# Token scoring, ranking and scatter folded into the unit plan, with normalisation moved to the Scalar engine and scratch buffers widened

A Trainium2 kernel in raw Bass, reviewed for correctness before it was run.

## The reference

~~~python
import numpy as np
import jax
import jax.numpy as jnp
def _softmax(x, axis=-1):
    return jax.nn.softmax(x, axis=axis)
def _gelu(x):
    return jax.nn.gelu(x, approximate=True)
def _silu(x):
    return jax.nn.silu(x)
def _sigmoid(x):
    return jax.nn.sigmoid(x)
def _layernorm(x, axis=-1, eps=1e-05):
    m = jnp.mean(x, axis=axis, keepdims=True)
    v = jnp.var(x, axis=axis, keepdims=True)
    return (x - m) / jnp.sqrt(v + eps)
def _scatter_add(tgt, idx, src, axis=0):
    return tgt.at[idx].add(src)
def _segment_sum(src, seg, n):
    return jax.ops.segment_sum(src, seg, n)
kernel_name = 'mk_audio_tower_d1_tok_audfeat768_r4_2f3e78'
def setup_inputs(seed: int=0):
    np.random.seed(seed)
    _w = jnp.asarray
    def _rec_inputs():
        import jax
        import jax.numpy as jnp
        _rk = jax.random.key(seed)
        x = -0.000183583 + 0.999963 * jax.random.normal(jax.random.fold_in(_rk, 1), (4, 750, 192), jnp.float32)
        return x
    x = _rec_inputs()
    def _L0_tok_setup():
        import jax, jax.numpy as jnp
        import numpy as np
        KEEP_RATIO = 0.7
        LN_EPS = 1e-05
        key = jax.random.key(seed)
        k1, k2 = jax.random.split(key)
        B, N, D = (16, 2048, 192)
        x = jax.random.normal(k1, (B, N, D), dtype=jnp.float32)
        gamma = jnp.ones((D,), dtype=jnp.float32)
        beta = jnp.zeros((D,), dtype=jnp.float32)
        w = jax.random.normal(k2, (D,), dtype=jnp.float32) * (1.0 / np.sqrt(D))
        b = jnp.zeros((1,), dtype=jnp.float32)
        return {'x': x, 'gamma': gamma, 'beta': beta, 'w': w, 'b': b}
    _L0_tok_all = _L0_tok_setup()
    _L0_tok_in = {k: v for k, v in _L0_tok_all.items() if k in ('gamma', 'beta', 'w', 'b')}
    del _L0_tok_all
    def _L0_attn_setup():
        import math
        import jax, jax.numpy as jnp
        import numpy as np
        D_MODEL = 192
        N_HEAD = 12
        HEAD_DIM = D_MODEL // N_HEAD
        ROPE_BASE = 10000.0
        EPS = 1e-06
        def rotary_cache(seq_len, head_dim, base=ROPE_BASE):
            half = head_dim // 2
            freq = 1.0 / base ** (jnp.arange(half, dtype=jnp.float32) / half)
            freqs = jnp.arange(seq_len, dtype=jnp.float32)[:, None] * freq[None, :]
            return (jnp.cos(freqs), jnp.sin(freqs))
        def apply_rope(x, cos, sin):
            cos = cos.astype(x.dtype)
            sin = sin.astype(x.dtype)
            x1 = x[..., ::2]
            x2 = x[..., 1::2]
            out = jnp.stack((x1 * cos - x2 * sin, x1 * sin + x2 * cos), axis=-1)
            return out.reshape(x.shape)
        key = jax.random.key(seed)
        kx, kq, kk, kv, kp = jax.random.split(key, 5)
        B, S, D = (2, 512, D_MODEL)
        x = jax.random.normal(kx, (B, S, D), dtype=jnp.float32)
        scale = 0.02
        Wq = jax.random.normal(kq, (D, D), dtype=jnp.float32) * scale
        Wk = jax.random.normal(kk, (D, D), dtype=jnp.float32) * scale
        Wv = jax.random.normal(kv, (D, D), dtype=jnp.float32) * scale
        Wproj = jax.random.normal(kp, (D, D), dtype=jnp.float32) * scale
        return {'x': x, 'Wq': Wq, 'Wk': Wk, 'Wv': Wv, 'Wproj': Wproj}
    _L0_attn_all = _L0_attn_setup()
    _L0_attn_in = {k: v for k, v in _L0_attn_all.items() if k in ('Wq', 'Wk', 'Wv', 'Wproj')}
    del _L0_attn_all
    def _L0_ffn_setup():
        import jax, jax.numpy as jnp
        import numpy as np
        B, T, DM, DF, E, K = (4, 256, 192, 768, 8, 2)
        key = jax.random.key(seed)
        k0, k1, k2, k3 = jax.random.split(key, 4)
        x = jax.random.normal(k0, (B, T, DM), jnp.float32)
        Wg = jax.random.normal(k1, (DM, E), jnp.float32) * 0.02
        W1 = jax.random.normal(k2, (E, DM, DF), jnp.float32) * 0.02
        b1 = jnp.zeros((E, DF), jnp.float32)
        W2 = jax.random.normal(k3, (E, DF, DM), jnp.float32) * 0.02
        b2 = jnp.zeros((E, DM), jnp.float32)
        return {'x': x, 'Wg': Wg, 'W1': W1, 'b1': b1, 'W2': W2, 'b2': b2}
    _L0_ffn_all = _L0_ffn_setup()
    _L0_ffn_in = {k: v for k, v in _L0_ffn_all.items() if k in ('Wg', 'W1', 'b1', 'W2', 'b2')}
    del _L0_ffn_all
    return {'x': x, 'L0_tok_gamma': _L0_tok_in['gamma'], 'L0_tok_beta': _L0_tok_in['beta'], 'L0_tok_w': _L0_tok_in['w'], 'L0_tok_b': _L0_tok_in['b'], 'L0_attn_Wq': _L0_attn_in['Wq'], 'L0_attn_Wk': _L0_attn_in['Wk'], 'L0_attn_Wv': _L0_attn_in['Wv'], 'L0_attn_Wproj': _L0_attn_in['Wproj'], 'L0_ffn_Wg': _L0_ffn_in['Wg'], 'L0_ffn_W1': _L0_ffn_in['W1'], 'L0_ffn_b1': _L0_ffn_in['b1'], 'L0_ffn_W2': _L0_ffn_in['W2'], 'L0_ffn_b2': _L0_ffn_in['b2']}
def reference(x, L0_tok_gamma, L0_tok_beta, L0_tok_w, L0_tok_b, L0_attn_Wq, L0_attn_Wk, L0_attn_Wv, L0_attn_Wproj, L0_ffn_Wg, L0_ffn_W1, L0_ffn_b1, L0_ffn_W2, L0_ffn_b2):
    import jax
    import jax.numpy as jnp
    def _L0_tok_ref(x, gamma, beta, w, b):
        import jax, jax.numpy as jnp
        import numpy as np
        KEEP_RATIO = 0.7
        LN_EPS = 1e-05
        B, N, D = x.shape
        mu = jnp.mean(x, axis=-1, keepdims=True)
        var = jnp.mean(jnp.square(x - mu), axis=-1, keepdims=True)
        xn = (x - mu) * jax.lax.rsqrt(var + LN_EPS) * gamma + beta
        scores = jnp.einsum('bnd,d->bn', xn, w) + b[0]
        k = int(N * KEEP_RATIO)
        _, idx = jax.lax.top_k(scores, k)
        x_kept = jnp.take_along_axis(x, idx[..., None], axis=1)
        return x_kept
    def _L0_attn_ref(x, Wq, Wk, Wv, Wproj):
        import math
        import jax, jax.numpy as jnp
        import numpy as np
        D_MODEL = 192
        N_HEAD = 12
        HEAD_DIM = D_MODEL // N_HEAD
        ROPE_BASE = 10000.0
        EPS = 1e-06
        def rotary_cache(seq_len, head_dim, base=ROPE_BASE):
            half = head_dim // 2
            freq = 1.0 / base ** (jnp.arange(half, dtype=jnp.float32) / half)
            freqs = jnp.arange(seq_len, dtype=jnp.float32)[:, None] * freq[None, :]
            return (jnp.cos(freqs), jnp.sin(freqs))
        def apply_rope(x, cos, sin):
            cos = cos.astype(x.dtype)
            sin = sin.astype(x.dtype)
            x1 = x[..., ::2]
            x2 = x[..., 1::2]
            out = jnp.stack((x1 * cos - x2 * sin, x1 * sin + x2 * cos), axis=-1)
            return out.reshape(x.shape)
        B, S, D = x.shape
        H, hd = (N_HEAD, HEAD_DIM)
        def heads(W):
            return (x @ W.T).reshape(B, S, H, hd).transpose(0, 2, 1, 3)
        q, k, v = (heads(Wq), heads(Wk), heads(Wv))
        cos, sin = rotary_cache(S, hd)
        cos = cos[None, None]
        sin = sin[None, None]
        q = apply_rope(q, cos, sin)
        k = apply_rope(k, cos, sin)
        scores = jnp.einsum('bhsd,bhtd->bhst', q.astype(jnp.float32), k.astype(jnp.float32))
        scores = scores / math.sqrt(hd)
        weights = jax.lax.erf(scores) + 1.0
        mask = jnp.tril(jnp.ones((S, S), dtype=bool))[None, None]
        weights = jnp.where(mask, weights, 0.0)
        denom = jnp.maximum(weights.sum(axis=-1, keepdims=True), EPS)
        y = jnp.einsum('bhst,bhtd->bhsd', weights, v.astype(jnp.float32)) / denom
        y = y.astype(v.dtype)
        y = y.transpose(0, 2, 1, 3).reshape(B, S, D)
        return y @ Wproj.T
    def _L0_ffn_ref(x, Wg, W1, b1, W2, b2):
        import jax, jax.numpy as jnp
        import numpy as np
        B, T, DM, DF, E, K = (4, 256, 192, 768, 8, 2)
        m = x.shape[-1]
        xs = x.reshape(-1, m)
        S = xs.shape[0]
        n_exp = W1.shape[0]
        logits = xs @ Wg
        probs = jax.nn.softmax(logits, axis=-1)
        topv, topi = jax.lax.top_k(probs, K)
        cw = topv / jnp.sum(topv, axis=-1, keepdims=True)
        combine_weights = cw.T
        eid_flat = topi.T.reshape(-1)
        dispatch_mask = jnp.argsort(eid_flat)
        e_sorted = eid_flat[dispatch_mask]
        dispatched = xs[dispatch_mask % S]
        expert_outputs = jnp.zeros_like(dispatched)
        for e in range(n_exp):
            sel = (e_sorted == e)[:, None].astype(dispatched.dtype)
            h = jax.nn.relu(dispatched @ W1[e] + b1[e])
            expert_outputs = expert_outputs + sel * (h @ W2[e] + b2[e])
        rerouted = jnp.zeros((S * K, m), expert_outputs.dtype).at[dispatch_mask].set(expert_outputs)
        rerouted = rerouted.reshape(K, S, m)
        combined = jnp.einsum('ks,ksm->sm', combine_weights, rerouted)
        return combined.reshape(x.shape).astype(x.dtype)
    h = _L0_tok_ref(x, L0_tok_gamma, L0_tok_beta, L0_tok_w, L0_tok_b)
    h = h + _L0_attn_ref(_layernorm(h, axis=-1), L0_attn_Wq, L0_attn_Wk, L0_attn_Wv, L0_attn_Wproj)
    h = h + _L0_ffn_ref(_layernorm(h, axis=-1), L0_ffn_Wg, L0_ffn_W1, L0_ffn_b1, L0_ffn_W2, L0_ffn_b2)
    return h
_drawn_inputs = setup_inputs
def setup_inputs(seed=0):
    import zlib
    import numpy as np
    out = dict(_drawn_inputs(seed))
    spreads = {'L0_tok_gamma': (1.0, 0.2),
     'L0_tok_beta': (0.0, 0.1),
     'L0_ffn_b1': (0.0, 0.298),
     'L0_ffn_b2': (0.0, 0.1)}
    factors = {'L0_attn_Wq': 8.0, 'L0_attn_Wk': 8.0, 'L0_attn_Wv': 3.789, 'L0_attn_Wproj': 3.858}
    for name, (base, spread) in spreads.items():
        noise = np.random.default_rng([zlib.crc32(name.encode()), seed]).standard_normal(out[name].shape)
        drawn = base * np.exp(spread * noise) if base else spread * noise
        out[name] = jnp.asarray(drawn.astype(out[name].dtype))
    for name, factor in factors.items():
        out[name] = (out[name] * factor).astype(out[name].dtype)
    return out
~~~

## The kernel before

This version passed the check below.

Parts that the change does not touch are left out, as marked.

~~~python
from contextlib import ExitStack
import numpy as np
import concourse.bass as bass
from concourse import mybir
F32 = mybir.dt.float32
BF16 = mybir.dt.bfloat16
I32 = mybir.dt.int32
U32 = mybir.dt.uint32
ALU = mybir.AluOpType
ACT = mybir.ActivationFunctionType
AX = mybir.AxisListType
B, N, D = 4, 750, 192
KEEP = int(N * 0.7)
HEADS, HD = 12, 16
E, F = 8, 768
TIN, NIN = 125, 6
TOK, NT = 105, 5
C = D // 2
PAIRS = HEADS // 2
HALF = HD // 2
P = 128
NTA = B * NT
ROWS = B * KEEP
SMALL = 690
TILES = (2 * ROWS + E * (P - 1)) // P
META_GROUPS = (slice(0, 8), slice(8, TILES))
ROW = D + 4
LN_EPS = 1e-5
DEN_EPS = 1e-6
S0 = 115
PIECES = [(0, S0, KEEP - S0, 0), (1, 128, KEEP - 128, 410), (0, 0, S0, 807),
          (2, 256, KEEP - 256, 922), (3, 384, KEEP - 384, 1191)]
RUN = 1332
RUN0 = 512 - (KEEP - S0)
TAIL = KEEP - 512
D1, D2, D3 = 0.10836966378404583, -0.0026960067293568426, 4.653028531935965e-05
ROOT = -float(min(np.roots([1.0, D2 / D3, D1 / D3, 1.0 / D3]), key=lambda z: abs(z.imag)).real)
QUAD1, QUAD0 = D2 / D3 - ROOT, 1.0 / (D3 * ROOT)
K0, K1 = 1.01124489655701, 1.274538823519078
MIX0 = 0.555126294782942
MIX1 = 1.0 - MIX0
SCORE_SCALE = 1.0 / HD ** 0.5
Q_BLOCKS = [0, 0, 0, 1, 1, 1, 2, 2]
K_BLOCKS = [0, 1, 2, 0, 1, 2, 0, 1]
MASKED = -1e6
ROUTER_AT = ((16, 17, 18, 19, 20, 21, 22, 23, 24, 25, 26, 27, 28, 29, 29, 30, 31, 32, 33),
             (16, 17, 17, 17, 18, 18, 18, 19, 20, 21, 22, 22, 23, 23, 24, 24, 24, 24, 24))
def build_plan():
    plan = [("rank", b) for b in range(B)]
    plan += [("xT", 0), ("q", 0), ("hi", 0), ("mid", 0), ("k", 0), ("hi", 1), ("mid", 1), ("v", 0), ("tail", 0)]
    after = {(b, h): [] for b in range(B) for h in range(HEADS)}
    def late(b, h):
        return after.get((b + h // HEADS, h % HEADS), ending)
    ending = []
    for b in range(B):
        if b:
            late(b, 2).append(("v", b))
            late(b, 3).append(("tail", b))
        for pair in range(HEADS // 2):
            late(b, 2 * pair + 3).append(("av", 6 * b + pair, 0))
# ... lines 61 to 64 left out
        if b + 1 < B:
            late(b, 2).append(("xT", b + 1))
            late(b, 3).append(("q", b + 1))
            late(b, 5).append(("hi", 2 * b + 2))
            late(b, 6).extend([("mid", 2 * b + 2), ("k", b + 1)])
            late(b, 8).append(("hi", 2 * b + 3))
            late(b, 9).append(("mid", 2 * b + 3))
        for h, u in zip(ROUTER_AT[b == B - 2],
                        [("yT", b), ("proj", b)] + [("z", b, t) for t in range(NT)] +
# ... lines 74 to 76 left out
    for b in range(B):
        for h in range(HEADS):
            after[b, h].sort(key=lambda u: ("av", "o", "oT", "v", "xT").index(u[0]) if u[0] in ("av", "o", "oT", "v", "xT") else 9)
            plan += [("head", b, h)] + after[b, h]
    plan += [("flush",)] + ending
    return plan
SLOTTED = ("rank", "xT", "q", "k", "v", "tail", "head", "oT", "yT", "proj", "zT", "logit", "count")
def build_program(nc, x, gamma, beta, w, b_score, wqT, wkT, wvT, wpT, wg, w1, b1, w2, b2,
                  rope_cos, rope_sin, count, token_no, out):
    plan = build_plan()
    unit_of = {}
    for u in plan:
# ... lines 89 to 95 left out
    with ctx:
        def sb(name, shape, dt=F32):
            return ctx.enter_context(nc.sbuf_tensor(name, shape, dt))
        def dram(name, shape, dt=F32):
            return nc.dram_tensor(name, shape, dt, kind="Internal").ap()
        def sem(name):
            return ctx.enter_context(nc.semaphore(name))
# ... lines 103 to 143 left out
        sq_tail, cub_tail = arena[0:TAIL, 21102:21102 + hs], arena[0:TAIL, 21258:21258 + hs]
        idx = arena[:, 21414:21414 + B * NIN].bitcast(U32)
        w2_sb = arena[:, 12288:21504]
        xn = g_area[0:TIN, 0:24 * 384].rearrange("p (t d) -> p t d", t=B * NIN)
        pad_row = g_area[:, 9216:9216 + ROW]
        sig = g_area[:, :].rearrange("p (h m s) -> p h m s", h=4, m=2)
# ... lines 150 to 160 left out
        x_tile = g_area[:, 7616:7616 + 2 * D].rearrange("p (r d) -> p r d", r=2)
        used = {"front": 0, "small": 0}
        def tiny(where, parts_, *dims, dt=F32):
            area, size = {"front": (o_front, 2 * KEEP), "small": (small, SMALL)}[where]
            n, at = int(np.prod(dims)), used[where]
            used[where] += n
# ... lines 167 to 170 left out
            if len(dims) == 2:
                v = v.rearrange("p (a b) -> p a b", a=dims[0])
            if len(dims) == 3:
                v = v.rearrange("p (a b c) -> p a b c", a=dims[0], b=dims[1])
            return v
        o_front = o_sb[:, :, :].rearrange("p a s -> p (a s)")
        later = tiny("front", TIN, TIN)
        stats = tiny("front", P, NIN, 6)
        mv = tiny("front", P, B * NIN, 2)
        var_e, rs, rs_t, score = (tiny("front", P, B * NIN) for _ in range(4))
        cnt = tiny("front", P, B * NIN, 4)
        konst = tiny("front", P, 2)
        token_sb = tiny("front", P, NTA + 1)
        half_quad = tiny("small", P, 1)
        den = tiny("small", P, NT, 4)
        mv2 = tiny("small", P, NTA, 2)
        rs2 = tiny("small", P, NTA)
        var2, rs2_t = tiny("small", P, NT), tiny("small", P, NT)
        front = cub[0:TIN, 0, :]
        gw = front[:, 0:D]
        gam_bc = front[:, D:2 * D]
        bet_bc = front[:, 2 * D:3 * D]
        w_bc = front[:, 3 * D:4 * D]
        junk = front[:, 4 * D:5 * D]
        sdiag = cub[0:TIN, 1, 0:NIN * TIN].rearrange("p (t j) -> p t j", t=NIN)
        cmp_junk = sq[0:TIN, 0, 0:N]
        prob, cand, cand2, hot1, hot2, both = (tiny("small", TOK, NT, E) for _ in range(6))
        posf = cand
        stats2 = prob.rearrange("p t e -> p (t e)")[:, 0:NT * 6].rearrange("p (t s) -> p t s", t=NT)
        top1, top2, ind, sums = (tiny("small", TOK, NT) for _ in range(4))
        pos1, pos2 = tiny("small", TOK, NTA, dt=U32), tiny("small", TOK, NTA, dt=U32)
        totals, run_tot, carry = (tiny("small", P, E, NT) for _ in range(3))
        rows_e, chunks_e, last_tile, ends, base, n_new, c_new, tmp_e, old_e = (tiny("small", P, E) for _ in range(9))
        c_int = tiny("small", P, E, dt=I32)
        used_tiles = tiny("small", P, 1)
        eid_f, eid_add = tiny("small", P, TILES), totals.rearrange("p e t -> p (e t)")[:, 0:TILES]
        assert TILES <= E * NT
        slots = [ctx.enter_context(nc.psum_tensor(f"slot{i}", [P, 1536], F32)) for i in range(2)]
        o_ps = ctx.enter_context(nc.psum_tensor("o_ps", [P, 1024], F32))
        def slot(u):
            return slots[unit_of[u] % 2]
        x_in = [sem(f"x_in{b}") for b in range(B)]
        row_in, w_in, token_in, pad_set, pad_out = sem("row_in"), sem("w_in"), sem("token_in"), sem("pad_set"), sem("pad_out")
        const_set, vec_step = sem("const_set"), sem("vec_step")
        diag_ready, idx_ready = sem("diag_ready"), sem("idx_ready")
        scattered = [sem(f"scattered{b}") for b in range(B)]
        x_loaded, h_loaded = ([sem(f"{n}{b}") for b in range(B)] for n in ("x_loaded", "h_loaded"))
        psum_full, slot_free = sem("psum_full"), [sem("slot_free0"), sem("slot_free1")]
        xT_ready, rope_mul, rotated, hi_ready, rest_ready, mid_ready, parts_ready = (
            sem("xT_ready"), sem("rope_mul"), sem("rotated"), sem("hi_ready"), sem("rest_ready"),
            sem("mid_ready"), sem("parts_ready"))
        parts_out, stack_in = sem("parts_out"), [sem("stack_in0"), sem("stack_in1")]
        v_ready, sq_ready, cub_ready, sig_ready = (
            sem("v_ready"), sem("sq_ready"), sem("cub_ready"), sem("sig_ready"))
        lin_ready, quad_ready, quad_v, norm_ready = sem("lin_ready"), sem("quad_ready"), sem("quad_v"), sem("norm_ready")
        pool_step = sem("pool_step")
        av_done, o_ready, y_ready, yT_ready, z_ready, zT_ready = (
            sem("av_done"), sem("o_ready"), sem("y_ready"), sem("yT_ready"), sem("z_ready"), sem("zT_ready"))
        w1_in, w2_in, b2_in = sem("w1_in"), sem("w2_in"), sem("b2_in")
        shifted, prob_ready, hot_ready, pos_ready, eid_ready, dispatched, h_added, acc_in = (
            sem("shifted"), sem("prob_ready"), sem("hot_ready"), sem("pos_ready"), sem("eid_ready"),
            sem("dispatched"), sem("h_added"), sem("acc_in"))
        ones_row = sem("ones_row")
        tile_in = [sem(f"tile_in{i}") for i in range(2)]
        tT_full, tT_ready, w1_copied, hid_full, hid_copied, y_full, y_copied, y_out_ready = (
            sem("tT_full"), sem("tT_ready"), [sem("w1_copied0"), sem("w1_copied1")], sem("hid_full"),
            [sem("hid_copied0"), sem("hid_copied1")], sem("y_full"), sem("y_copied"), sem("y_out_ready"))
        meta_in = [sem(f"meta_in{i}") for i in range(2)]
        added = [sem(f"added{i}") for i in range(2)]
        dest_ready, dest_set, add_begun, out_done = sem("dest_ready"), sem("dest_set"), sem("add_begun"), sem("out_done")
        def wait_from_1(eng, semaphore, n):
            if not isinstance(n, int) or n > 0:
# ... lines 243 to 245 left out
        def buffers(u):
            if u[0] == "tail":
                return sq_tail, cub_tail, slot(u)[0:TAIL, 0:HEADS * TAIL]
            return sq[:, u[2] % 2, :], cub[:, u[2] % 2, :], slot(u)[:, RUN0:RUN0 + RUN]
        def two_before(u):
            _, b, *h = u
            former = ("tail", b - 1) if not h else ("head", b, h[0] - 2) if h[0] >= 2 else ("head", b - 1, HEADS + h[0] - 2)
            return nonlinear_of.get(former, -1) + 1
        def free_before(u):
# ... lines 255 to 264 left out
        def _(sp):
# ... lines 266 to 273 left out
            for dst, src in ((wqk_sb[:, 0], wqT), (wqk_sb[:, 1], wkT), (wv_sb, wvT), (wp_sb[:, :, :], wpT),
                             (wg_sb[:, :, :], wg.rearrange("(c p) e -> p c e", c=2)), (cos_sb, rope_cos),
                             (sin_sb, rope_sin), (count_sb[:, :], count.rearrange("(a d) -> a d", a=1).broadcast_to([P, TILES]))):
                sp.dma_start(dst, src).then_inc(w_in, 16)
            sp.wait_ge(pad_set, 1)
            sp.dma_start(disp_d.rearrange("(t p) d -> p t d", p=P),
                         pad_row.unsqueeze(1).broadcast_to([P, TILES, ROW])).then_inc(pad_out, 16)
            sp.dma_start(acc_d[ROWS:ROWS + P, :], pad_row[:, 0:D]).then_inc(pad_out, 16)
            def load_sorted(b):
                sp.wait_ge(scattered[b], 16 * NIN)
                rows = sorted_d[N * b:N * b + KEEP, :].rearrange("(t p) d -> p t d", p=TOK)
                sp.dma_start(z[:, NT * b:NT * (b + 1), 0:D], rows[:, :, D:2 * D]).then_inc(x_loaded[b], 16)
# ... lines 286 to 333 left out
            rows = disp_d.rearrange("(t p) d -> p t d", p=P)
            for group, tiles in enumerate(META_GROUPS):
                sp.dma_start(meta[:, tiles], rows[:, tiles, D:ROW]).then_inc(meta_in[group], 16)
            with sp.Fori(0, TILES // 2 - 1) as j:
                for par in range(2):
# ... lines 339 to 346 left out
        def _(g):
# ... lines 348 to 357 left out
            g.memset(ident[:, :], 0.0)
            g.memset(later, 1.0)
            g.memset(tri, 0.0)
            link(g.memset(before[:, :], 1.0))
            g.affine_select(out=ident[:, :], in_=ident[:, :], compare_op=ALU.not_equal, fill=1.0, base=0,
                            pattern=[[-1, P]], channel_multiplier=1)
            g.affine_select(out=tri, in_=tri, compare_op=ALU.is_ge, fill=MASKED, base=0,
                            pattern=[[1, P]], channel_multiplier=-1)
            g.affine_select(out=later, in_=later, compare_op=ALU.is_gt, fill=0.0, base=0,
                            pattern=[[-1, TIN]], channel_multiplier=1)
            link(g.affine_select(out=before[:, :], in_=before[:, :], compare_op=ALU.is_gt, fill=0.0, base=0,
                                 pattern=[[1, TOK]], channel_multiplier=-1))
            g.tensor_copy(ident_b, ident[:, :]).then_inc(const_set, 1)
            for b in range(B):
                g.wait_ge(idx_ready, b + 1)
                for t in range(NIN * b, NIN * (b + 1)):
                    g.indirect_dma_start(sorted_d, bass.IndirectOffsetOnAxis(idx[0:TIN, t:t + 1], 0),
                                         xn[:, t, :], None).then_inc(scattered[b], 16)
            def rotate(m):
                g.wait_ge(rope_mul, m + 1)
                if m:
                    g.wait_ge(parts_ready, m)
                g.tensor_tensor(rot[:, 0, :], rot_c[:, 0, :], rot_s[:, 1, :], ALU.subtract)
                g.tensor_tensor(rot[:, 1, :], rot_s[:, 0, :], rot_c[:, 1, :], ALU.add).then_inc(rotated, 1)
            def rest(m):
                g.wait_ge(hi_ready, m + 1)
                g.tensor_tensor(rot, rot, parts[:, 0], ALU.subtract).then_inc(rest_ready, 1)
            def low(m):
                g.wait_ge(mid_ready, m + 1)
                g.wait_ge(rest_ready, m + 1)
                if m:
                    g.wait_ge(parts_out, 16 * m)
                g.tensor_tensor(parts[:, 2], rot, parts[:, 1], ALU.subtract).then_inc(parts_ready, 1)
            for u in plan:
                if u[0] in ("q", "k"):
                    rotate(2 * u[1] + (u[0] == "k"))
                elif u[0] == "hi":
                    rest(u[1])
                elif u[0] == "mid":
                    low(u[1])
                elif u[0] == "z":
                    _, b, t = u
                    g.wait_ge(norm_ready, b + 1)
                    t += NT * b
                    g.tensor_scalar(z[:, t, 0:D], hres[:, t, :], mv2[0:TOK, t, 0:1], rs2[0:TOK, t:t + 1],
                                    ALU.subtract, ALU.mult).then_inc(z_ready, 1)
                elif u[0] == "disp":
                    _, b, t = u
                    if b == 0 and t == 0:
                        g.wait_ge(pad_out, 32)
                    g.wait_ge(pos_ready, b + 1)
                    g.wait_ge(z_ready, NT * (b + 1))
                    for pos in (pos1, pos2):
                        g.indirect_dma_start(disp_d, bass.IndirectOffsetOnAxis(pos[:, NT * b + t:NT * b + t + 1], 0),
                                             z[:, NT * b + t, :], None).then_inc(dispatched, 16)
            g.wait_ge(acc_in, 16 * B)
            for group in range(2):
                g.wait_ge(dest_ready, group + 1)
            def add_tile(par, i, former):
                g.tensor_copy(dest_now[:, par:par + 1], dest[:, bass.ds(i, 1)]).then_inc(dest_set, 1)
                g.wait_ge(dest_set, i + 1)
                g.wait_ge(y_out_ready, i + 1)
                if former is not None:
                    g.wait_ge(added[1 - par], former)
                g.sem_inc(add_begun, 1)
                g.indirect_dma_start(acc_d, bass.IndirectOffsetOnAxis(dest_now[:, par:par + 1], 0),
                                     y_tile[:, par, :], None, compute_op=ALU.add).then_inc(added[par], 16)
            add_tile(0, 0, None)
            add_tile(1, 1, 16)
            with g.Fori(1, TILES // 2) as j:
# ... lines 428 to 430 left out
        def _(act):
            def evacuate_T(u, dst, ready):
# ... lines 433 to 438 left out
                act.wait_ge(ready, count_of[u[0]])
                act.sem_inc(slot_free[free_before(u)[0]], 1)
            count_of = {}
            pending = []
            def sigmoids():
                if not pending:
                    return
                u = pending.pop(0)
                n = nonlinear_of[u]
                act.wait_ge(cub_ready, n + 1)
                b = u[1]
                if u[0] == "tail":
                    if b:
                        act.wait_ge(av_done, PAIRS * b)
                    dst = [g_tail[:, i].rearrange("p h s -> p (h s)") for i in range(2)]
                else:
                    pair = PAIRS * b + u[2] // 2
                    if pair >= 2:
                        act.wait_ge(av_done, pair - 1)
                    dst = [sig[:, u[2] % 4, i, :] for i in range(2)]
                src = buffers(u)[1]
                act.activation(dst[0], src, ACT.Sigmoid, scale=2 * K0 * D3 * SCORE_SCALE)
                act.activation(dst[1], src, ACT.Sigmoid, scale=2 * K1 * D3 * SCORE_SCALE).then_inc(sig_ready, 1)
            act.wait_ge(pad_out, 32)
            for b in range(B):
                act.wait_ge(scattered[b], 16 * NIN)
            for u in plan:
                kind = u[0]
                count_of[kind] = count_of.get(kind, 0) + 1
                if kind == "xT":
                    if u[1]:
                        full(act, ("v", u[1] - 1))
                    evacuate_T(u, xT, xT_ready)
                elif kind == "zT":
                    evacuate_T(u, yT, zT_ready)
                elif kind == "yT":
                    if u[1]:
                        full(act, ("logit", u[1] - 1))
                    evacuate_T(u, yT, yT_ready)
                elif kind == "hi":
                    m = u[1]
                    act.wait_ge(rotated, m + 1)
                    if m:
                        act.wait_ge(parts_out, 16 * m)
                    act.activation(parts[:, 0], rot, ACT.Copy).then_inc(hi_ready, 1)
                elif kind == "mid":
                    act.wait_ge(rest_ready, u[1] + 1)
                    act.activation(parts[:, 1], rot, ACT.Copy).then_inc(mid_ready, 1)
                elif kind == "v":
# ... lines 488 to 491 left out
                    for i, mix in enumerate((2 * MIX0, 2 * MIX1)):
                        for bank in range(2):
                            act.activation(v_mix5[:, i, 2 * bank:2 * bank + 2, :, 0:HD],
                                           s[:, 512 * bank:512 * bank + 2 * D].rearrange("p (t h d) -> p t h d", t=2, h=HEADS),
                                           ACT.Copy, scale=mix)
                        last = act.activation(v_mix5[0:TAIL, i, 4, :, 0:HD],
                                              s[0:TAIL, 1024:1024 + D].rearrange("p (h d) -> p h d", h=HEADS),
                                              ACT.Copy, scale=mix)
                    last.then_inc(v_ready, 1)
                    act.wait_ge(v_ready, u[1] + 1)
                    act.sem_inc(slot_free[free_before(u)[0]], 1)
                elif kind in ("tail", "head"):
                    n = nonlinear_of[u]
                    full(act, u)
                    before_last = two_before(u)
                    if before_last:
                        act.wait_ge(cub_ready, before_last)
                    s = slot(u)
                    a, _, run = buffers(u)
                    act.activation(a, run, ACT.Square, scale=SCORE_SCALE).then_inc(sq_ready, 1)
                    if on_scalar(u):
                        act.wait_ge(sq_ready, n + 1)
                        act.activation(quad[:, :], a, ACT.Square, bias=half_quad[:, 0:1]).then_inc(quad_ready, 1)
                    sigmoids()
                    pending.append(u)
                elif kind == "flush":
                    sigmoids()
                elif kind == "pick":
                    act.wait_ge(shifted, u[1] + 1)
                    act.activation(prob, cand, ACT.Sigmoid)
                    act.activation(cand2, cand, ACT.Sigmoid, scale=-1.0).then_inc(prob_ready, 1)
                elif kind == "o":
                    q = u[1]
# ... lines 525 to 560 left out
        def _(dve):
# ... lines 562 to 567 left out
            def rsqrt(y, t, a):
                link(v.tensor_scalar(y.bitcast(I32), a.bitcast(I32), -0.5, 1597463007.0, ALU.mult, ALU.add))
                for _ in range(3):
                    link(v.tensor_tensor(t, y, y, ALU.mult))
                    link(v.scalar_tensor_tensor(out=t, in0=t, scalar=-0.5, in1=a, op0=ALU.mult, op1=ALU.mult))
                    link(v.scalar_tensor_tensor(out=y, in0=t, scalar=1.5, in1=y, op0=ALU.add, op1=ALU.mult))
            v.memset(cnt[0:TIN], 0.0)
            v.memset(half_quad, QUAD1 / 2)
            v.memset(o_ps[:, :], 0.0)
            v.memset(v_mix5[:, 0, :, :, HD:HD + 1], 2 * MIX0)
            link(v.memset(v_mix5[:, 1, :, :, HD:HD + 1], 2 * MIX1))
            dve.wait_ge(row_in, 64)
            v.tensor_tensor(gw, gam_bc, w_bc, ALU.mult)
            link(v.scalar_tensor_tensor(out=junk, in0=bet_bc, scalar=1.0, in1=w_bc, op0=ALU.mult, op1=ALU.mult,
                                        accum_out=konst[0:TIN, 0:1]))
            link(v.tensor_tensor(konst[0:TIN, 0:1], konst[0:TIN, 0:1], konst[0:TIN, 1:2], ALU.add))
            def score_batch(b):
                dve.wait_ge(x_in[b], 16)
                tiles = range(NIN * b, NIN * (b + 1))
                for t in tiles:
                    last = v.bn_stats(stats[0:TIN, t % NIN, :], xn[:, t, 0:D])
                link(last)
                for t in tiles:
                    last = v.bn_aggr(mv[0:TIN, t, :], stats[0:TIN, t % NIN, :])
                link(last)
                s = slice(NIN * b, NIN * (b + 1))
                link(v.tensor_scalar(var_e[0:TIN, s], mv[0:TIN, s, 1], LN_EPS, None, ALU.add))
                rsqrt(rs[0:TIN, s], rs_t[0:TIN, s], var_e[0:TIN, s])
                for t in tiles:
                    last = v.tensor_scalar(xn[:, t, D:2 * D], xn[:, t, 0:D], mv[0:TIN, t, 0:1], rs[0:TIN, t:t + 1],
                                           ALU.subtract, ALU.mult)
                link(last)
                for t in tiles:
                    last = v.scalar_tensor_tensor(out=junk, in0=xn[:, t, D:2 * D], scalar=1.0, in1=gw,
                                                  op0=ALU.mult, op1=ALU.mult, accum_out=score[0:TIN, t:t + 1])
                    link(last)
                link(v.tensor_scalar(score[0:TIN, s], score[0:TIN, s], konst[0:TIN, 0:1], None, ALU.add))
                if b == 0:
                    dve.wait_ge(const_set, 1)
                else:
                    full(dve, ("rank", b - 1))
                v.tensor_tensor(sdiag, ident[0:TIN, 0:TIN].unsqueeze(1).broadcast_to([TIN, NIN, TIN]),
                                score[0:TIN, s].unsqueeze(2).broadcast_to([TIN, NIN, TIN]), ALU.mult).then_inc(diag_ready, 1)
            def rank_batch(b):
                u = ("rank", b)
                full(dve, u)
                ps = slot(u)
                for t in range(NIN):
                    tt = NIN * b + t
                    s = score[0:TIN, tt:tt + 1]
                    c0, c1 = TIN * t, TIN * (t + 1)
                    if t:
                        link(v.tensor_scalar(cmp_junk[:, 0:c0], ps[0:TIN, 0:c0], s, None, ALU.is_ge, ALU.add,
                                             accum_out=cnt[0:TIN, tt, 0:1]))
                    if t < NIN - 1:
                        link(v.tensor_scalar(cmp_junk[:, c1:N], ps[0:TIN, c1:N], s, None, ALU.is_gt, ALU.add,
                                             accum_out=cnt[0:TIN, tt, 1:2]))
                    link(v.tensor_scalar(cmp_junk[:, c0:c1], ps[0:TIN, c0:c1], s, None, ALU.is_gt, ALU.add,
                                         accum_out=cnt[0:TIN, tt, 2:3]))
                    link(v.scalar_tensor_tensor(out=cmp_junk[:, c0:c1], in0=ps[0:TIN, c0:c1], scalar=s, in1=later,
                                                op0=ALU.is_equal, op1=ALU.mult, accum_out=cnt[0:TIN, tt, 3:4]))
                dve.sem_inc(slot_free[free_before(u)[0]], 1)
                s = slice(NIN * b, NIN * (b + 1))
                link(v.tensor_reduce(rs_t[0:TIN, s], cnt[0:TIN, s, :], AX.X, ALU.add))
                v.tensor_scalar(idx[0:TIN, s], rs_t[0:TIN, s], float(N * b), None, ALU.add).then_inc(idx_ready, 1)
            score_batch(0)
            for b in range(B):
                if b + 1 < B:
                    score_batch(b + 1)
                rank_batch(b)
            def wide8(a):
                return a.unsqueeze(2).broadcast_to([TOK, NT, E])
            numbers = count_sb[0:TOK, 0:E].unsqueeze(1).broadcast_to([TOK, NT, E])
            def pick(top, hot):
                link(v.tensor_reduce(top, prob, AX.X, ALU.max))
                link(v.tensor_tensor(cand, prob, wide8(top), ALU.is_equal))
                link(v.scalar_tensor_tensor(out=cand, in0=cand, scalar=-float(E), in1=numbers, op0=ALU.mult, op1=ALU.add))
                link(v.tensor_reduce(ind, cand, AX.X, ALU.min))
                link(v.tensor_scalar(ind, ind, float(E), None, ALU.add))
                link(v.tensor_tensor(hot, numbers, wide8(ind), ALU.is_equal))
            def choose_first(b):
                dve.wait_ge(prob_ready, b + 1)
# ... lines 650 to 656 left out
            def choose_second(b):
                tt = slice(NT * b, NT * (b + 1))
                link(v.scalar_tensor_tensor(out=prob, in0=hot1, scalar=-2.0, in1=prob, op0=ALU.mult, op1=ALU.add))
                pick(top2, hot2)
                v.tensor_tensor(both, hot1, hot2, ALU.add).then_inc(hot_ready, 1)
                link(v.tensor_tensor(sums, top1, top2, ALU.add))
                link(v.reciprocal(sums, sums))
                v.tensor_tensor(z[:, tt, D + 2], top1, sums, ALU.mult)
                link(v.tensor_tensor(z[:, tt, D + 3], top2, sums, ALU.mult))
            def count_rows(u):
                full(dve, u)
                ps = slot(u)
                link(v.tensor_copy(totals, ps[:, 512:512 + NT * E].rearrange("p (t e) -> p e t", e=E)))
                link(v.tensor_tensor_scan(run_tot.rearrange("p e t -> p (e t)"), carry.rearrange("p e t -> p (e t)"),
                                          totals.rearrange("p e t -> p (e t)"), 0.0, ALU.mult, ALU.add))
                link(v.tensor_tensor(n_new, rows_e, run_tot[:, :, NT - 1], ALU.add))
                link(v.tensor_scalar(c_int, n_new, float(P - 1), None, ALU.add))
                link(v.tensor_scalar(c_int, c_int, 7, None, ALU.arith_shift_right))
                link(v.tensor_copy(c_new, c_int))
# ... lines 676 to 685 left out
            def place_rows(b):
                link(v.tensor_scalar(old_e, chunks_e, float(P), None, ALU.mult))
                link(v.tensor_tensor(cand2, posf, per_e(old_e), ALU.is_lt))
                link(v.tensor_tensor(old_e, last_tile, base, ALU.subtract))
                link(v.tensor_scalar(old_e, old_e, 1.0, None, ALU.add))
                link(v.tensor_tensor(cand2, cand2, per_e(old_e), ALU.mult))
                link(v.tensor_tensor(old_e, base, chunks_e, ALU.subtract))
                link(v.tensor_tensor(cand2, cand2, per_e(old_e), ALU.add))
                link(v.scalar_tensor_tensor(out=posf, in0=cand2, scalar=float(P), in1=posf, op0=ALU.mult, op1=ALU.add))
                tt = slice(NT * b, NT * (b + 1))
                for hot, pos in ((hot1, pos1), (hot2, pos2)):
                    link(v.tensor_tensor(cand2, posf, hot, ALU.mult))
                    link(v.tensor_reduce(ind, cand2, AX.X, ALU.add))
                    link(v.tensor_copy(pos[:, tt], ind))
                dve.sem_inc(pos_ready, 1)
            def note_tiles():
                link(v.tensor_scalar(tmp_e, tmp_e, 0.0, None, ALU.is_gt))
                link(v.tensor_tensor(old_e, ends, last_tile, ALU.subtract))
                link(v.scalar_tensor_tensor(out=old_e, in0=old_e, scalar=-1.0, in1=tmp_e, op0=ALU.add, op1=ALU.mult))
                v.tensor_tensor(last_tile, last_tile, old_e, ALU.add)
                v.tensor_copy(rows_e, n_new)
                v.tensor_copy(chunks_e, c_new)
                v.tensor_copy(used_tiles, ends[:, E - 1:E])
                link(v.tensor_scalar(eid_add, count_sb[:, :], ends[:, 0:1], None, ALU.is_ge))
                for e in range(1, E):
                    link(v.scalar_tensor_tensor(out=eid_add, in0=count_sb[:, :], scalar=ends[:, e:e + 1], in1=eid_add,
                                                op0=ALU.is_ge, op1=ALU.add))
                link(v.scalar_tensor_tensor(out=eid_add, in0=eid_add, scalar=float(E), in1=eid_add, op0=ALU.is_lt, op1=ALU.mult))
                link(v.tensor_tensor(eid_f, eid_f, eid_add, ALU.add))
            for a in (rows_e, chunks_e, last_tile, used_tiles, eid_f):
                v.memset(a, 0.0)
            link(v.memset(carry, 1.0))
            link(v.memset(carry[:, :, 0:1], 0.0))
            quads = {True: 0, False: 0}
            dve.wait_ge(w_in, 16 * 8)
            for u in plan:
                kind = u[0]
                if kind in ("q", "k"):
                    m = 2 * u[1] + (kind == "k")
                    full(dve, u)
                    s = slot(u)
                    if m:
                        dve.wait_ge(rotated, m)
                    wide = s[0:C, 0:1024].rearrange("p (a s) -> p a s", a=2)[:, :, 0:350]
                    rest_ = s[0:C, 1024:1374].rearrange("p (a s) -> p a s", a=2)
                    for table, dst in ((cos_sb, rot_c), (sin_sb, rot_s)):
                        v.tensor_tensor(dst[:, :, 0:350], wide, table[:, 0:350].unsqueeze(1).broadcast_to([C, 2, 350]), ALU.mult)
                        last = v.tensor_tensor(dst[:, :, 350:KEEP], rest_, table[:, 350:KEEP].unsqueeze(1).broadcast_to([C, 2, 175]), ALU.mult)
                    last.then_inc(rope_mul, 1)
                    dve.wait_ge(rope_mul, m + 1)
                    dve.sem_inc(slot_free[free_before(u)[0]], 1)
                elif kind in ("tail", "head"):
                    n = nonlinear_of[u]
                    a, c, run = buffers(u)
# ... lines 740 to 744 left out
                    if on_scalar(u):
                        factor, const, done = quad[:, :], QUAD0 - QUAD1 * QUAD1 / 4, quad_ready
                    else:
                        v.scalar_tensor_tensor(out=a, in0=a, scalar=QUAD1, in1=a, op0=ALU.add, op1=ALU.mult).then_inc(quad_v, 1)
                        factor, const, done = a, QUAD0, quad_v
                    dve.wait_ge(lin_ready, n + 1)
                    dve.sem_inc(slot_free[free_before(u)[0]], 1)
                    quads[on_scalar(u)] += 1
                    dve.wait_ge(done, quads[on_scalar(u)])
# ... lines 754 to 791 left out
                elif kind == "logit":
# ... lines 793 to 795 left out
                    if u[1]:
                        dve.wait_ge(hot_ready, u[1])
                    v.tensor_tensor(cand, raw, wide8(ind), ALU.subtract).then_inc(shifted, 1)
                    dve.wait_ge(shifted, u[1] + 1)
                    dve.sem_inc(slot_free[free_before(u)[0]], 1)
# ... lines 801 to 820 left out
            def relu_b(par, i):
                dve.wait_ge(hid_full, i + 1)
                wait_from_1(dve, y_full, i - 1)
                v.tensor_scalar(hidT[:, par, 3:6], slots[par][:, 1024:1024 + 3 * P].rearrange("p (k t) -> p k t", k=3),
                                0.0, None, ALU.max).then_inc(hid_copied[1], 1)
            def row_weights(group):
                t = META_GROUPS[group]
# ... lines 828 to 835 left out
            def weigh_result(par, i, j):
# ... lines 837 to 840 left out
                wait_from_1(dve, added[par], 16 * j)
                v.tensor_scalar(y_tile[:, par, :], b2_row, weight[:, bass.ds(i, 1)], None, ALU.mult).then_inc(y_out_ready, 1)
                dve.wait_ge(y_out_ready, i + 1)
            def tile_round(par, i, j):
# ... lines 845 to 861 left out
        def _(pe):
# ... lines 863 to 871 left out
            for u in plan:
# ... lines 873 to 885 left out
                elif kind in ("q", "k"):
                    pe.wait_ge(xT_ready, u[1] + 1)
                    pe.wait_ge(w_in, 16 * 8)
                    for two in range(2):
                        for lo, hi, at in ((0, 350, 512 * two), (350, KEEP, 1024 + 175 * two)):
# ... lines 891 to 926 left out
                elif kind == "av":
# ... lines 928 to 940 left out
                    if m == 1:
                        pe.wait_ge(sig_ready, nonlinear_of[("tail", b)] + 1)
                        for i in range(2):
                            for h in (h0, h0 + 1):
# ... lines 945 to 1027 left out
def kernel(x, L0_tok_gamma, L0_tok_beta, L0_tok_w, L0_tok_b, L0_attn_Wq, L0_attn_Wk, L0_attn_Wv, L0_attn_Wproj,
# ... lines 1029 to 1048 left out
    args = [nc.dram_tensor(k, a.shape, mybir.dt.from_np(a.dtype), kind="ExternalInput").ap() for k, a in arrays.items()]
    out = nc.dram_tensor("out", (B, KEEP, D), F32, kind="ExternalOutput").ap()
# ... lines 1051 to 1054 left out
~~~

## The change

The front of the kernel scored and ranked all four batches before any attention work began. The new version makes scoring, ranking and scattering plan units, so the first batch's transpose, Q and K work starts while batches 2 and 3 are still being ranked. The Scalar engine now writes the normalised rows as `x*rs - mean*rs`, while the Vector engine takes scores straight from the centred input. Wider scratch in `quad` and `sq` gives each instruction its own output, so most per-instruction waits in scoring and ranking are dropped.

~~~diff
--- before.py
+++ after.py
@@ -45,10 +45,11 @@
 MASKED = -1e6
 ROUTER_AT = ((16, 17, 18, 19, 20, 21, 22, 23, 24, 25, 26, 27, 28, 29, 29, 30, 31, 32, 33),
              (16, 17, 17, 17, 18, 18, 18, 19, 20, 21, 22, 22, 23, 23, 24, 24, 24, 24, 24))
 def build_plan():
-    plan = [("rank", b) for b in range(B)]
-    plan += [("xT", 0), ("q", 0), ("hi", 0), ("mid", 0), ("k", 0), ("hi", 1), ("mid", 1), ("v", 0), ("tail", 0)]
+    plan = [("score", 0), ("rank", 0), ("scatter", 0), ("score", 1), ("rank", 1), ("scatter", 1),
+            ("xT", 0), ("q", 0), ("hi", 0), ("mid", 0), ("score", 2), ("k", 0), ("hi", 1), ("mid", 1),
+            ("rank", 2), ("scatter", 2), ("score", 3), ("rank", 3), ("scatter", 3), ("v", 0), ("tail", 0)]
     after = {(b, h): [] for b in range(B) for h in range(HEADS)}
     def late(b, h):
         return after.get((b + h // HEADS, h % HEADS), ending)
     ending = []
@@ -176,9 +177,9 @@
         o_front = o_sb[:, :, :].rearrange("p a s -> p (a s)")
         later = tiny("front", TIN, TIN)
         stats = tiny("front", P, NIN, 6)
         mv = tiny("front", P, B * NIN, 2)
-        var_e, rs, rs_t, score = (tiny("front", P, B * NIN) for _ in range(4))
+        var_e, rs, rs_t, shift, score = (tiny("front", P, B * NIN) for _ in range(5))
         cnt = tiny("front", P, B * NIN, 4)
         konst = tiny("front", P, 2)
         token_sb = tiny("front", P, NTA + 1)
         half_quad = tiny("small", P, 1)
@@ -190,11 +191,12 @@
         gw = front[:, 0:D]
         gam_bc = front[:, D:2 * D]
         bet_bc = front[:, 2 * D:3 * D]
         w_bc = front[:, 3 * D:4 * D]
-        junk = front[:, 4 * D:5 * D]
+        junk = quad[0:TIN, 0:NIN * D].rearrange("p (t d) -> p t d", t=NIN)
         sdiag = cub[0:TIN, 1, 0:NIN * TIN].rearrange("p (t j) -> p t j", t=NIN)
-        cmp_junk = sq[0:TIN, 0, 0:N]
+        cmp_junk = sq[0:TIN, :, :].rearrange("p a s -> p (a s)")[:, 0:NIN * (N + TIN + 1) // 2].bitcast(BF16).rearrange(
+            "p (t j) -> p t j", t=NIN)
         prob, cand, cand2, hot1, hot2, both = (tiny("small", TOK, NT, E) for _ in range(6))
         posf = cand
         stats2 = prob.rearrange("p t e -> p (t e)")[:, 0:NT * 6].rearrange("p (t s) -> p t s", t=NT)
         top1, top2, ind, sums = (tiny("small", TOK, NT) for _ in range(4))
@@ -214,8 +216,9 @@
         const_set, vec_step = sem("const_set"), sem("vec_step")
         diag_ready, idx_ready = sem("diag_ready"), sem("idx_ready")
         scattered = [sem(f"scattered{b}") for b in range(B)]
         x_loaded, h_loaded = ([sem(f"{n}{b}") for b in range(B)] for n in ("x_loaded", "h_loaded"))
+        rs_ready, xn_ready = sem("rs_ready"), sem("xn_ready")
         psum_full, slot_free = sem("psum_full"), [sem("slot_free0"), sem("slot_free1")]
         xT_ready, rope_mul, rotated, hi_ready, rest_ready, mid_ready, parts_ready = (
             sem("xT_ready"), sem("rope_mul"), sem("rotated"), sem("hi_ready"), sem("rest_ready"),
             sem("mid_ready"), sem("parts_ready"))
@@ -367,10 +370,11 @@
                             pattern=[[-1, TIN]], channel_multiplier=1)
             link(g.affine_select(out=before[:, :], in_=before[:, :], compare_op=ALU.is_gt, fill=0.0, base=0,
                                  pattern=[[1, TOK]], channel_multiplier=-1))
             g.tensor_copy(ident_b, ident[:, :]).then_inc(const_set, 1)
-            for b in range(B):
+            def scatter(b):
                 g.wait_ge(idx_ready, b + 1)
+                g.wait_ge(xn_ready, b + 1)
                 for t in range(NIN * b, NIN * (b + 1)):
                     g.indirect_dma_start(sorted_d, bass.IndirectOffsetOnAxis(idx[0:TIN, t:t + 1], 0),
                                          xn[:, t, :], None).then_inc(scattered[b], 16)
             def rotate(m):
@@ -388,9 +392,11 @@
                 if m:
                     g.wait_ge(parts_out, 16 * m)
                 g.tensor_tensor(parts[:, 2], rot, parts[:, 1], ALU.subtract).then_inc(parts_ready, 1)
             for u in plan:
-                if u[0] in ("q", "k"):
+                if u[0] == "scatter":
+                    scatter(u[1])
+                elif u[0] in ("q", "k"):
                     rotate(2 * u[1] + (u[0] == "k"))
                 elif u[0] == "hi":
                     rest(u[1])
                 elif u[0] == "mid":
@@ -444,8 +450,12 @@
                 if not pending:
                     return
                 u = pending.pop(0)
                 n = nonlinear_of[u]
+                if n == 0:
+                    act.wait_ge(pad_out, 32)
+                    for b in range(B):
+                        act.wait_ge(scattered[b], 16 * NIN)
                 act.wait_ge(cub_ready, n + 1)
                 b = u[1]
                 if u[0] == "tail":
                     if b:
@@ -458,15 +468,18 @@
                     dst = [sig[:, u[2] % 4, i, :] for i in range(2)]
                 src = buffers(u)[1]
                 act.activation(dst[0], src, ACT.Sigmoid, scale=2 * K0 * D3 * SCORE_SCALE)
                 act.activation(dst[1], src, ACT.Sigmoid, scale=2 * K1 * D3 * SCORE_SCALE).then_inc(sig_ready, 1)
-            act.wait_ge(pad_out, 32)
-            for b in range(B):
-                act.wait_ge(scattered[b], 16 * NIN)
             for u in plan:
                 kind = u[0]
                 count_of[kind] = count_of.get(kind, 0) + 1
-                if kind == "xT":
+                if kind == "score":
+                    act.wait_ge(rs_ready, u[1] + 1)
+                    for t in range(NIN * u[1], NIN * (u[1] + 1)):
+                        last = act.activation(xn[:, t, D:2 * D], xn[:, t, 0:D], ACT.Identity, bias=shift[0:TIN, t:t + 1],
+                                              scale=rs[0:TIN, t:t + 1])
+                    last.then_inc(xn_ready, 1)
+                elif kind == "xT":
                     if u[1]:
                         full(act, ("v", u[1] - 1))
                     evacuate_T(u, xT, xT_ready)
                 elif kind == "zT":
@@ -501,8 +514,10 @@
                     act.wait_ge(v_ready, u[1] + 1)
                     act.sem_inc(slot_free[free_before(u)[0]], 1)
                 elif kind in ("tail", "head"):
                     n = nonlinear_of[u]
+                    if n == 0:
+                        act.wait_ge(idx_ready, B)
                     full(act, u)
                     before_last = two_before(u)
                     if before_last:
                         act.wait_ge(cub_ready, before_last)
@@ -577,9 +592,9 @@
             v.memset(v_mix5[:, 0, :, :, HD:HD + 1], 2 * MIX0)
             link(v.memset(v_mix5[:, 1, :, :, HD:HD + 1], 2 * MIX1))
             dve.wait_ge(row_in, 64)
             v.tensor_tensor(gw, gam_bc, w_bc, ALU.mult)
-            link(v.scalar_tensor_tensor(out=junk, in0=bet_bc, scalar=1.0, in1=w_bc, op0=ALU.mult, op1=ALU.mult,
+            link(v.scalar_tensor_tensor(out=junk[:, 0], in0=bet_bc, scalar=1.0, in1=w_bc, op0=ALU.mult, op1=ALU.mult,
                                         accum_out=konst[0:TIN, 0:1]))
             link(v.tensor_tensor(konst[0:TIN, 0:1], konst[0:TIN, 0:1], konst[0:TIN, 1:2], ALU.add))
             def score_batch(b):
                 dve.wait_ge(x_in[b], 16)
@@ -592,16 +607,16 @@
                 link(last)
                 s = slice(NIN * b, NIN * (b + 1))
                 link(v.tensor_scalar(var_e[0:TIN, s], mv[0:TIN, s, 1], LN_EPS, None, ALU.add))
                 rsqrt(rs[0:TIN, s], rs_t[0:TIN, s], var_e[0:TIN, s])
+                link(v.scalar_tensor_tensor(out=shift[0:TIN, s], in0=mv[0:TIN, s, 0], scalar=-1.0, in1=rs[0:TIN, s],
+                                            op0=ALU.mult, op1=ALU.mult))
+                dve.sem_inc(rs_ready, 1)
                 for t in tiles:
-                    last = v.tensor_scalar(xn[:, t, D:2 * D], xn[:, t, 0:D], mv[0:TIN, t, 0:1], rs[0:TIN, t:t + 1],
-                                           ALU.subtract, ALU.mult)
+                    last = v.scalar_tensor_tensor(out=junk[:, t % NIN], in0=xn[:, t, 0:D], scalar=mv[0:TIN, t, 0:1], in1=gw,
+                                                  op0=ALU.subtract, op1=ALU.mult, accum_out=score[0:TIN, t:t + 1])
                 link(last)
-                for t in tiles:
-                    last = v.scalar_tensor_tensor(out=junk, in0=xn[:, t, D:2 * D], scalar=1.0, in1=gw,
-                                                  op0=ALU.mult, op1=ALU.mult, accum_out=score[0:TIN, t:t + 1])
-                    link(last)
+                link(v.tensor_tensor(score[0:TIN, s], score[0:TIN, s], rs[0:TIN, s], ALU.mult))
                 link(v.tensor_scalar(score[0:TIN, s], score[0:TIN, s], konst[0:TIN, 0:1], None, ALU.add))
                 if b == 0:
                     dve.wait_ge(const_set, 1)
                 else:
@@ -615,27 +630,21 @@
                 for t in range(NIN):
                     tt = NIN * b + t
                     s = score[0:TIN, tt:tt + 1]
                     c0, c1 = TIN * t, TIN * (t + 1)
+                    out = cmp_junk[:, t]
                     if t:
-                        link(v.tensor_scalar(cmp_junk[:, 0:c0], ps[0:TIN, 0:c0], s, None, ALU.is_ge, ALU.add,
-                                             accum_out=cnt[0:TIN, tt, 0:1]))
+                        v.tensor_scalar(out[:, 0:c0], ps[0:TIN, 0:c0], s, None, ALU.is_ge, ALU.add, accum_out=cnt[0:TIN, tt, 0:1])
                     if t < NIN - 1:
-                        link(v.tensor_scalar(cmp_junk[:, c1:N], ps[0:TIN, c1:N], s, None, ALU.is_gt, ALU.add,
-                                             accum_out=cnt[0:TIN, tt, 1:2]))
-                    link(v.tensor_scalar(cmp_junk[:, c0:c1], ps[0:TIN, c0:c1], s, None, ALU.is_gt, ALU.add,
-                                         accum_out=cnt[0:TIN, tt, 2:3]))
-                    link(v.scalar_tensor_tensor(out=cmp_junk[:, c0:c1], in0=ps[0:TIN, c0:c1], scalar=s, in1=later,
-                                                op0=ALU.is_equal, op1=ALU.mult, accum_out=cnt[0:TIN, tt, 3:4]))
+                        v.tensor_scalar(out[:, c1:N], ps[0:TIN, c1:N], s, None, ALU.is_gt, ALU.add, accum_out=cnt[0:TIN, tt, 1:2])
+                    v.tensor_scalar(out[:, c0:c1], ps[0:TIN, c0:c1], s, None, ALU.is_gt, ALU.add, accum_out=cnt[0:TIN, tt, 2:3])
+                    last = v.scalar_tensor_tensor(out=out[:, N:N + TIN], in0=ps[0:TIN, c0:c1], scalar=s, in1=later,
+                                                  op0=ALU.is_equal, op1=ALU.mult, accum_out=cnt[0:TIN, tt, 3:4])
+                link(last)
                 dve.sem_inc(slot_free[free_before(u)[0]], 1)
                 s = slice(NIN * b, NIN * (b + 1))
                 link(v.tensor_reduce(rs_t[0:TIN, s], cnt[0:TIN, s, :], AX.X, ALU.add))
                 v.tensor_scalar(idx[0:TIN, s], rs_t[0:TIN, s], float(N * b), None, ALU.add).then_inc(idx_ready, 1)
-            score_batch(0)
-            for b in range(B):
-                if b + 1 < B:
-                    score_batch(b + 1)
-                rank_batch(b)
             def wide8(a):
                 return a.unsqueeze(2).broadcast_to([TOK, NT, E])
             numbers = count_sb[0:TOK, 0:E].unsqueeze(1).broadcast_to([TOK, NT, E])
             def pick(top, hot):
@@ -716,12 +725,16 @@
                 v.memset(a, 0.0)
             link(v.memset(carry, 1.0))
             link(v.memset(carry[:, :, 0:1], 0.0))
             quads = {True: 0, False: 0}
-            dve.wait_ge(w_in, 16 * 8)
             for u in plan:
                 kind = u[0]
-                if kind in ("q", "k"):
+                if kind == "score":
+                    score_batch(u[1])
+                elif kind == "rank":
+                    rank_batch(u[1])
+                elif kind in ("q", "k"):
+                    dve.wait_ge(w_in, 16 * 8)
                     m = 2 * u[1] + (kind == "k")
                     full(dve, u)
                     s = slot(u)
                     if m:
~~~

## The check

The check is the build for the chip, then a run in the instruction-level simulator with its race detector on. The run must end, and the outputs must be finite and agree with the reference within bounds. The ways it can end:

A. it passes
B. a data race: two accesses to the same memory (SBUF, PSUM or DRAM) that nothing orders, a PSUM bank conflict among them
C. a semaphore race: a wait that different increments can meet, or an increment or clear that is not ordered with a wait and can change what the wait sees
D. deadlock or hang: instructions wait on each other for ever, whether the build finds the cycle, the simulator stops, or the run times out
E. NaN or inf turns up in an output or on the way
F. wrong values: finite, but they differ from the reference by more than the check allows
G. a read of memory that was never written or still holds another tile's data, or an access out of bounds
H. the build refuses the kernel: no space, an operand or instruction that the hardware rules do not allow, or a check of the builder such as low-precision accumulation
I. the chip stops the program with an error

## The review, before the run

**Progress of the new order (most risk).**
- Slotted units now run rank0, rank1, xT0, q0, k0, rank2, rank3, v0, tail0, as units 0 to 8. Slot 0 is freed by DVE rank0, ACT xT0, DVE k0 and DVE rank3; slot 1 by rank1, q0 and rank2. Each release comes before the next user in every engine's order.
- ACT runs score0, score1, xT0, hi0, mid0, score2, hi1, mid1, score3. Score2 needs `rs_ready` 3, which DVE gives right after q0. Score3 needs 4, given after rank2, whose slot q0 freed.
- Pool runs scatter0, scatter1, rotate/rest/low for m=0 and m=1, then scatter2 and scatter3. `low(0)` gives the `parts_ready` that `rotate(1)` awaits.
- The exposed edge is `act.wait_ge(parts_out, 16 * m)` in hi1, and its twin in `low(1)`. If SP called `load_sorted(2)` before sending part 0, it would wait on `scattered[2]`. Pool issues that only after `low(1)`, which would be a cycle. SP's order is in unseen, unchanged lines. That `load_sorted` is a function suggests calls spread through the plan. Calling `load_sorted(0)` and `load_sorted(1)` before sending part 0 would not close that cycle. This place deserves the least trust.

**xn, rs and shift.**
- DVE links `shift`, then does `dve.sem_inc(rs_ready, 1)`; ACT waits for `u[1] + 1`. Batches use disjoint columns.
- ACT writes only columns D:2D while DVE reads 0:D.
- Scatter waits on both `idx_ready` and `xn_ready`, so both row halves are final. Each semaphore has one incrementer and rises once per batch.

**g_area (xn, pad_row, sig).** The `pad_out` and `scattered` waits moved from ACT's start to the sigmoid with `n == 0`. That is tail 0, the first entry in `pending`. Apart from `xn` itself, ACT's earlier writes go to xT, parts, v_mix5, sq_tail and sq. All of these are live beside `sig` when the next batch is prepared during heads, so they cannot share its bytes.

**quad and sq as scratch.**
- `junk` takes 6·192 = 1152 columns of `quad`, against a run of 1332.
- `cmp_junk` takes 6·876/2 = 2628 fp32 columns of the 2·1332 = 2664 in `sq`. As bf16 that is 5256 elements, or 6 rows of 876.
- ACT first overwrites either after `act.wait_ge(idx_ready, B)`, and every DVE scratch write precedes the fourth increment.

**Removed links.**
- Within one tile the four outputs 0:c0, c1:N, c0:c1 and N:N+125 are disjoint, each tile has its own row, and the `cnt` columns differ.
- `link(last)` precedes the reduction and the slot release. The kernel already linked only the last of a run of `bn_stats`.
- Odd bf16 boundaries (c0 = 125) share a word but no byte, and the Trainium skill's SBUF page allows 2-byte starts for bf16.

**sdiag and front in cub.** Score b waits for rank b-1 to be full before rewriting `sdiag`. Heads reuse `cub` only after rank3 on DVE.

**PSUM.** The two slots take three banks each and `o_ps` takes two. ACT evacuating xT0 and DVE ranking use opposite slots.

**Space.** The front tinies total 125+36+48+120+96+2+21 = 448 of 1050 columns.

**Operands.**
- Identity takes per-partition scale and bias, as the ScalarE page states.
- The bf16 output beside an fp32 `accum_out` could meet a builder check, but the stored values are 0 or 1 and the sum stays in fp32.
- The local `out` in `rank_batch` shadows only the DRAM argument, which that function does not use.

**Weights.** `dve.wait_ge(w_in, 16 * 8)` now sits at q and k, before the first table use. The five accumulator memsets now run before scoring and touch only the small area.

**Numerics.** rs·Σ(x−μ)·gw plus the constant equals the old score up to about 1e-7. With 750 unit-spread scores in each of four batches, a shift of that size flips about 0.05 pairs in expectation. The tie logic is unchanged.

Chances: A 0.77, B 0.04, C 0.01, D 0.10, E 0.005, F 0.035, G 0.01, H 0.025, I 0.005.

Forecast: A.

## The result

The version passed the check.

## Which parts matter

Each of these was run through the same check:

- the change without its part at lines 462 to 505 (from `act.wait_ge(pad_out, 32)`) of the kernel before: deadlocked ("DeadlockException: Deadlock detected! / simulate(): machine quiescent with 29 timeline(s) still parked — deadlock: /   core 0 I-1677: parked on SemWait { wait: SyncWait { sync_type: semaphore, id: 127, ant_name: Some("psum_full"), wait_mode: sem_ge_imm, wait_value: Some(4), wait_reg: None }, receive_overhead_ns: 7 }")
- the change without its part at lines 619 to 723 (from `if t:`) of the kernel before: was refused by the build ("IndexError: slice (Some(125), Some(750), None) for dimension 1 is out of range [0, 6] for [125, 6, 876] /   line 1066, in kernel: build_program(nc, *args, out) /   line 575, in build_program: @block.vector")

## Why

**The new `score` units needed their own branch on the Scalar engine.** One run bears on this; it dropped the branch and put the old waits back at the head of the stream together. Without the part from `act.wait_ge(pad_out, 32)` on, that engine has no `score` branch, so nothing raises `xn_ready`. It also stands at the head of its stream waiting for `scattered[0]`. On Pool, the first `scatter` reaches `g.wait_ge(xn_ready, b + 1)` before it issues any DMA.

The Scalar engine waits for Pool, Pool waits for an increment that nothing gives, and the run deadlocked. The one parked wait printed is `psum_full` at 4. Slotted units run rank0, rank1, xT0, q0, so this is probably the wait for q0. Q0 needs `xT_ready`, which the stuck Scalar engine never gives.

Putting the four `scattered` waits back at the head, with the branch kept, should also deadlock (not run). The Scalar engine would wait for `scattered[0]` before it runs score 0, and Pool's first scatter waits for the `xn_ready` that score 0 gives.

**The moved waits still guard `g_area`.** `sig` covers `xn` and `pad_row`. The sigmoids first run for the unit with `n == 0`, and there the engine waits for `pad_out` 32 and every `scattered[b]`. Dropping them could let sigmoids overwrite rows a scatter is still reading (not run).

**Rows are whole before they are scattered.** The Scalar engine writes `xn[:, t, D:2 * D]`, and Vector gives the indices. Scatter waits on both `idx_ready` and `xn_ready`. Vector links `shift` before `dve.sem_inc(rs_ready, 1)`, so scale and bias are ready.

**Scratch in `quad` and `sq`.** `junk` needs 6·192 = 1152 columns of `quad`, within a run of 1332. `cmp_junk` needs 6·876/2 = 2628 of 2664 fp32 columns. `act.wait_ge(idx_ready, B)` holds the Scalar engine's first square until rank 3 is over. Tail 0 also takes the slot that rank 3 releases after `link(last)`, so the slot order appears to hold those squares back as well. The wait was not dropped alone; the first reduced run dropped it together with the `score` branch.

**Removed links.** Each tile writes its own row of `cmp_junk`. The pieces 0:c0, c0:c1, c1:N and N:N+125 are disjoint, as are the `cnt` columns. `link(last)` stands before the reduction and the slot release. The race detector accepted this.

The second reduced run shows that the three-axis `cmp_junk` and the rewritten loop belong together. The old `cmp_junk[:, c1:N]` at t = 0 is 125:750 on an axis of 6, which is the slice the build refused. That run says nothing about timing or races.

**Slots.** Slot 0 serves rank0, xT0, k0, rank3, tail0; slot 1 serves rank1, q0, rank2, v0. In each engine's order the release comes before the next user.

**What is not settled.** SP's order between sending parts and `load_sorted`, the body of `link`, and the writers of `o_sb` are in left-out lines. The pass shows that no cycle or race appeared, not which line prevents it. The new score formula is shown only to keep the result within bounds on the inputs used.

## On a chip

The pass leaves open whether the unlinked comparison run, with bf16 pieces meeting at odd columns and accumulator outputs in neighbouring words, behaves the same on silicon. The Trainium skill's SBUF page allows a bf16 operand to start at any multiple of 2 bytes, but the measurements it lists at such addresses cover VectorE's reads of SBUF and not its writes; its VectorE page warns that a same-engine read after a write needs a semaphore, which `link(last)` appears meant to supply; the helper's body is left out. Whether the overlap makes the kernel faster is shown by nothing here.

## The review in hindsight

The forecast was right. What decided it was walking the new plan engine by engine: the Scalar, Pool and Vector orders with the values of `rs_ready`, `xn_ready`, `parts_ready` and the slot releases. The first reduced run fits this: it deadlocked once the Scalar engine's side was missing.

The review put most of its remaining doubt on SP, `act.wait_ge(parts_out, 16 * m)` against `load_sorted(2)`. SP's side of that edge lies in left-out lines, and the pass answers it.

One place was counted for space only. The "front" scratch, including `rs` and `shift`, lives in `o_sb`, and the Scalar engine now reads it during `score` 3. The review did not say what keeps the first write of `o_sb` behind that. If the Scalar engine's "o" branch is the first writer, its waits for `idx_ready` and for every `scattered[b]` cover it, since Pool waits for `xn_ready` before each scatter, but that branch is left out.

The estimate of "about 0.05 pairs" flipped in rank is reasoned and no run tests it.

## What to carry to other kernels

When a front phase is interleaved with later work, look at every wait that stood between the phases: left at the head of an engine's stream, it can wait for work that now depends on that same engine. If it is moved, check that it still stands before every access it guarded, such as the first write that reuses the memory, and check that each handoff to a new engine is covered by an increment and a wait. When waits between instructions of one engine are removed, check that each instruction has its own output and that a wait on the last one stands before the first reader. When a scratch buffer gains an axis, change every use with it.
